# A change to a kernel

A Trainium2 kernel in Tile for eight cores. Each change is traced through the code before it is run; then its result is given, and at the end why.

## The inputs

From the reference program:

~~~python
kernel_name = 'mk_sandwich_d1_jaxref_r8_258cbe'
~~~

The reference program's inputs, by name, type and shape, before any split over the cores:

~~~text
L0_attn_x: bfloat16 [4, 1024, 256]
L0_attn_q_w: bfloat16 [256, 256]
L0_attn_k_w: bfloat16 [256, 256]
L0_attn_v_w: bfloat16 [256, 256]
L0_attn_q_b: bfloat16 [256]
L0_attn_k_b: bfloat16 [256]
L0_attn_v_b: bfloat16 [256]
L0_attn_out_w: bfloat16 [256, 256]
L0_attn_out_b: bfloat16 [256]
L0_ffn_ln1_w: bfloat16 [256]
L0_ffn_ln2_w: bfloat16 [256]
L0_ffn_Wq: bfloat16 [256, 256]
L0_ffn_Wk: bfloat16 [256, 256]
L0_ffn_Wv: bfloat16 [256, 256]
L0_ffn_Wo: bfloat16 [256, 256]
L0_ffn_A: bfloat16 [256, 16]
L0_ffn_B: bfloat16 [16, 1024]
L0_ffn_W_in_base: bfloat16 [1024, 256]
L0_ffn_W_up_base: bfloat16 [1024, 256]
L0_ffn_W_down: bfloat16 [256, 1024]
~~~

## The kernel

This version passes the check below.

~~~python
import numpy as np
import concourse.tile as tile
import concourse.bass as bass
from concourse import mybir
from concourse.libnrt import PhysicalAddress, get_dma_mask_from_physical, logical_to_physical_core_id
F = mybir.ActivationFunctionType
A = mybir.AluOpType
X = mybir.AxisListType
f32, f16, bf16, i32 = mybir.dt.float32, mybir.dt.float16, mybir.dt.bfloat16, mybir.dt.int32
NEG = -1.0e30
MS = 64.0
GROUPS = [list(range(8))]
def input_shard_spec():
    return {"L0_attn_x": (("core_a", "core_b"), None, None)}
def _consts():
    perm = np.zeros((2, 128, 128), np.float16)
    mask = np.zeros((2, 64, 128), np.float32)
    for h in range(2):
        for i in range(64):
            perm[h, 64 * h + i, i] = 1
            perm[h, 64 * (1 - h) + i, 64 + i] = 1
        mask[h, :, :64] = np.where(np.arange(64)[None, :] <= np.arange(64)[:, None], 0.0, NEG)
        mask[h, :, 64:] = 0.0 if h == 1 else NEG
    mask = np.stack([np.tile(m.reshape(2, 32, 128).transpose(1, 0, 2), (4, 1, 1)) for m in mask])
    sel = np.zeros((128, 2, 64), np.float32)
    for p in range(128):
        for b in range(2):
            sel[p, b, 32 * b + p % 32] = 1
    r1 = np.zeros((128, 8, 32), np.float16)
    r2 = np.zeros((128, 8, 32), np.float16)
    fold = np.zeros((128, 128), np.float16)
    for h in range(8):
        for d in range(16):
            r1[h * 16 + d, h, d] = 1
            r2[h * 16 + d, h, d] = 1
            if d < 8:
                r1[h * 16 + d + 8, h, 16 + d] = -1
            else:
                r1[h * 16 + d - 8, h, 16 + d] = 1
    kc = np.zeros((128, 1), np.float32)
    for h in range(4):
        for d in range(16):
            fold[32 * h + d, 32 * h + d] = 1
            fold[32 * h + 16 + d, 32 * h + d] = 1
        kc[32 * h + 16: 32 * h + 18] = -MS
    shn = np.zeros((128, 128), np.float16)
    for h in range(4):
        shn[32 * h:32 * h + 32, 32 * h + 16] = 1.0 / 384
    inv = 1.0 / 10000.0 ** (np.arange(0, 16, 2, dtype=np.float32) / np.float32(16))
    fr = np.arange(1024, dtype=np.float32)[:, None] * inv.astype(np.float32)[None]
    emb = np.concatenate([fr, fr], -1).astype(np.float32)
    cs = np.concatenate([np.cos(emb), np.sin(emb)], -1).T.astype(np.float32)
    rope = np.tile(cs, (4, 1)).reshape(128, 8, 2, 64)
    return perm, mask, sel, r1.reshape(128, 256), r2.reshape(128, 256), fold, shn, kc, np.ascontiguousarray(rope)
def kernel(tc, ins, outs):
    nc = tc.nc
    out = outs[0]
    I = {k: v for k, v in ins.items()}
    PE, ACT, DVE, POOL = nc.tensor, nc.scalar, nc.vector, nc.gpsimd
    perm_n, mask_n, sel_n, r1_n, r2_n, fold_n, shn_n, kc_n, rope_n = _consts()
    perm_d = nc.inline_tensor(perm_n, name="c_perm")
    mask_d = nc.inline_tensor(mask_n, name="c_mask")
    sel_d = nc.inline_tensor(sel_n, name="c_sel")
    r1_d = nc.inline_tensor(r1_n, name="c_r1")
    r2_d = nc.inline_tensor(r2_n, name="c_r2")
    fold_d = nc.inline_tensor(fold_n, name="c_fold")
    shn_d = nc.inline_tensor(shn_n, name="c_shn")
    off_n = np.zeros((128, 1), np.float32)
    off_n[16::32] = -1.5 / 16
    off_d = nc.inline_tensor(off_n, name="c_off")
    kc_d = nc.inline_tensor(kc_n, name="c_kc")
    rope_d = nc.inline_tensor(rope_n, name="c_rope")
    id32_d = nc.inline_tensor(np.eye(128, dtype=np.float32), name="c_id32")
    from contextlib import ExitStack
    with ExitStack() as st:
        cp = st.enter_context(tc.sbuf_pool(name="cp", bufs=1))
        wp = st.enter_context(tc.sbuf_pool(name="wp", bufs=2))
        pp = st.enter_context(tc.sbuf_pool(name="pp", bufs=4))
        sp = st.enter_context(tc.sbuf_pool(name="sp", bufs=4))
        big = st.enter_context(tc.psum_pool(name="big", bufs=2))
        acc = st.enter_context(tc.psum_pool(name="acc", bufs=1))
        fil = st.enter_context(tc.psum_pool(name="fil", bufs=3))
        def C(shape, dt, name, tag=None):
            return cp.tile(shape, dt, name=name, tag=tag or name)
        def BIG(dt=f32, n=1024):
            return big.tile([128, n], dt, name="bg", tag="bg")
        acc_t = acc.tile([128, 2, 256], f32, name="acc_t")
        turn = {"acc": 0}
        def ACC():
            turn["acc"] ^= 1
            return acc_t[:, turn["acc"], :]
        def MIS(dt=f32):
            return fil.tile([128, 512 if dt == f32 else 1024], dt, name="fl", tag="fl")
        def evac(o, i, eng=None):
            if eng == "act":
                nc.scalar.copy(out=o, in_=i)
            else:
                nc.vector.tensor_copy(out=o, in_=i)
        pid = nc.sync.partition_id()
        pid_p = nc.gpsimd.partition_id()
        h = pid % 2
        x_d = I["L0_attn_x"]
        xall = C([128, 8, 256], bf16, "xall")
        xr = x_d[0].rearrange("(s p) d -> p s d", p=128)
        for q in range(4):
            nc.sync.dma_start(out=xall[:, 2 * q:2 * q + 2, :], in_=xr[:, 2 * q:2 * q + 2, :])
        wn = {}
        for nm in ["q", "k", "v", "out"]:
            t = C([128, 2, 256], bf16, "wn_" + nm)
            nc.scalar.dma_start(out=t[:], in_=I[f"L0_attn_{nm}_w"].rearrange("(c p) i -> p c i", p=128))
            wn[nm] = t
        r1 = C([128, 256], f16, "r1"); nc.sync.dma_start(out=r1[:], in_=r1_d[:, :])
        perm = C([128, 128], f16, "perm")
        nc.sync.dma_start(out=perm[:], in_=perm_d[bass.ds(h, 1), :, :].rearrange("a p c -> p (a c)"))
        ident = C([128, 128], f16, "ident"); nc.sync.dma_start(out=ident[:], in_=perm_d[0])
        identb = C([128, 128], bf16, "identb"); nc.vector.tensor_copy(out=identb[:], in_=ident[:])
        rope = C([128, 8, 2, 64], f32, "rope")
        nc.sync.dma_start(out=rope[:, :, 0, :], in_=rope_d[:, :, bass.ds(h, 1), :].rearrange("p s a i -> p s (a i)"))
        nc.sync.dma_start(out=rope[:, :, 1, :], in_=rope_d[:, :, bass.ds(1 - h, 1), :].rearrange("p s a i -> p s (a i)"))
        fold = C([128, 128], f16, "fold"); nc.sync.dma_start(out=fold[:], in_=fold_d[:, :])
        shn = C([128, 128], f16, "shn"); nc.sync.dma_start(out=shn[:], in_=shn_d[:, :])
        mhalf = C([128, 4], f32, "mhalf"); nc.gpsimd.memset(mhalf[:], -0.5)
        off = C([128, 1], f32, "off"); nc.sync.dma_start(out=off[:], in_=off_d[:, :])
        kc = C([128, 1], f32, "kc"); nc.sync.dma_start(out=kc[:], in_=kc_d[:, :])
        bqk = C([128, 2, 2], bf16, "bqk")
        nc.gpsimd.dma_start(out=bqk[:, 0, :], in_=I["L0_attn_q_b"].rearrange("(c p) -> p c", p=128))
        nc.gpsimd.dma_start(out=bqk[:, 1, :], in_=I["L0_attn_k_b"].rearrange("(c p) -> p c", p=128))
        brow = C([1, 2, 256], bf16, "brow")
        nc.gpsimd.dma_start(out=brow[0:1, 0, :], in_=I["L0_attn_v_b"].rearrange("(o d) -> o d", o=1))
        nc.gpsimd.dma_start(out=brow[0:1, 1, :], in_=I["L0_attn_out_b"].rearrange("(o d) -> o d", o=1))
        ones = C([1, 128], bf16, "ones"); nc.gpsimd.memset(ones[:], 1.0)
        id32 = C([128, 128], f32, "id32"); nc.sync.dma_start(out=id32[:], in_=id32_d[:, :])
        xown = C([128, 4, 256], bf16, "xown")
        xh = x_d[0].rearrange("(t s o i) d -> i s t o d", s=2, o=2, i=64)
        for s2 in range(2):
            nc.sync.dma_start(out=xown[64 * s2:64 * s2 + 64, :, :],
                              in_=xh[:, s2, :, bass.ds(h, 1), :].rearrange("i t a d -> i t (a d)"))
        r2 = C([128, 256], f16, "r2"); nc.sync.dma_start(out=r2[:], in_=r2_d[:, :])
        mask = C([128, 2, 128], bf16, "mask")
        nc.gpsimd.dma_start(out=mask[:], in_=mask_d[bass.ds(pid_p % 2, 1), :, :, :].rearrange("a p b c -> p (a b) c"))
        sel = C([128, 2, 64], bf16, "sel"); nc.gpsimd.dma_start(out=sel[:], in_=sel_d[:, :, :])
        for nm in ["Wq", "Wk", "Wv", "Wo"]:
            t = C([128, 2, 256], bf16, "wn_" + nm)
            nc.sync.dma_start(out=t[:], in_=I["L0_ffn_" + nm].rearrange("(c p) i -> p c i", p=128))
            wn[nm] = t
        am = C([128, 2, 16], bf16, "am")
        nc.sync.dma_start(out=am[:], in_=I["L0_ffn_A"].rearrange("(c p) r -> p c r", p=128))
        bm = C([16, 1024], bf16, "bm"); nc.sync.dma_start(out=bm[:], in_=I["L0_ffn_B"][:, :])
        lnw = C([128, 2, 2], bf16, "lnw")
        nc.gpsimd.dma_start(out=lnw[:, 0, :], in_=I["L0_ffn_ln1_w"].rearrange("(c p) -> p c", p=128))
        nc.gpsimd.dma_start(out=lnw[:, 1, :], in_=I["L0_ffn_ln2_w"].rearrange("(c p) -> p c", p=128))
        lnwf = C([128, 2, 2], f32, "lnwf"); nc.gpsimd.tensor_copy(out=lnwf[:], in_=lnw[:])
        win = C([128, 2, 8, 256], bf16, "win")
        for k, nm in enumerate(["W_in_base", "W_up_base"]):
            nc.sync.dma_start(out=win[:, k], in_=I["L0_ffn_" + nm].rearrange("(c p) i -> p c i", p=128))
        wdn = C([128, 2, 1024], bf16, "wdn")
        nc.sync.dma_start(out=wdn[:], in_=I["L0_ffn_W_down"].rearrange("(c p) i -> p c i", p=128))
        CH = ((0, 4), (4, 2), (6, 2))
        aown = [C([128, 2, n, 64], f16, f"aown{c}") for c, (_, n) in enumerate(CH)]
        aoth = [C([128, 2, n, 64], f16, f"aoth{c}") for c, (_, n) in enumerate(CH)]
        gat = [C([128, 8, 256], bf16, f"gat{t}") for t in range(4)]
        for t in gat + aoth:
            nc.gpsimd.memset(t[:], 0.0)
        yout = [C([128, 256], bf16, f"yout{t}") for t in range(4)]
        def rsqrt(y, v):
            n = v.shape[-1]
            b = sp.tile([128, 4], f32, name="rs_b", tag="rs_b")[:, 0:n]
            nc.vector.tensor_scalar(b.bitcast(i32), v.bitcast(i32), 1, None, A.logical_shift_right)
            nc.vector.tensor_scalar(y.bitcast(i32), b.bitcast(i32), -1.0, 1597463007.0, A.mult, A.add)
            for it in range(3):
                nc.vector.tensor_tensor(b, y, y, A.mult)
                nc.vector.scalar_tensor_tensor(b, b, -0.5, v, A.mult, A.mult)
                nc.vector.scalar_tensor_tensor(y, b, 1.5, y, A.add, A.mult)
        def stats(mv, src):
            s6 = sp.tile([128, 6], f32, name="s6", tag="s6")
            nc.vector.bn_stats(s6[:], src)
            nc.vector.bn_aggr(mv, s6[:])
        def wtrans(src, rmat, name, eng, ln=None):
            w = C([128, 2, 512], bf16 if ln is None else f16, name)
            for ic in range(2):
                ps = MIS()
                for oc in range(2):
                    nc.tensor.matmul(ps[:, oc * 256:oc * 256 + 256], src[:, oc, ic * 128:ic * 128 + 128], rmat[:],
                                     start=True, stop=True)
                if ln is None:
                    evac(w[:, ic, :], ps[:, 0:512], eng)
                else:
                    nc.vector.tensor_scalar(w[:, ic, :], ps[:, 0:512], lnwf[:, ln, ic:ic + 1], None, A.mult)
            return w
        def wplain(src, name, eng, ln=None):
            w = C([128, 2, 256], bf16 if ln is None else f16, name)
            ps = MIS(bf16)
            for ic in range(2):
                for oc in range(2):
                    nc.tensor.transpose(ps[:, (ic * 2 + oc) * 128:(ic * 2 + oc + 1) * 128],
                                        src[:, oc, ic * 128:ic * 128 + 128], identb[:])
            if ln is None:
                evac(w[:].rearrange("p a b -> p (a b)"), ps[:, 0:512], eng)
            else:
                for ic in range(2):
                    nc.vector.tensor_scalar(w[:, ic, :], ps[:, ic * 256:ic * 256 + 256], lnwf[:, ln, ic:ic + 1], None,
                                            A.mult)
            return w
        wkT = wtrans(wn["k"], r1, "wkT", "act")
        wqT = wtrans(wn["q"], r1, "wqT", "act")
        bcol = C([128, 2, 4], f32, "bcol")
        ps = MIS()
        for j in range(2):
            for g in range(4):
                nc.tensor.matmul(ps[:, j * 4 + g:j * 4 + g + 1], r1[:, (g % 2) * 128:(g % 2) * 128 + 128],
                                 bqk[:, j, g // 2:g // 2 + 1], start=True, stop=True)
        evac(bcol[:].rearrange("p a b -> p (a b)"), ps[:, 0:8], "act")
        xnT = C([128, 2, 1024], f16, "xnT")
        mv = C([128, 8, 2], f32, "mv")
        rst = C([128, 8], f32, "rst")
        for half in range(2):
            for s in range(4 * half, 4 * half + 4):
                stats(mv[:, s, :], xall[:, s, :])
            hs_ = slice(4 * half, 4 * half + 4)
            va = sp.tile([128, 4], f32, name="va", tag="va")
            nc.vector.tensor_scalar(va[:], mv[:, hs_, 1], 1e-5, None, A.add)
            rsqrt(rst[:, hs_], va[:])
            for s in range(4 * half, 4 * half + 4):
                xn = wp.tile([128, 256], f16, name="xn", tag="xn", bufs=4)
                nc.vector.tensor_scalar(xn[:], xall[:, s, :], mv[:, s, 0:1], rst[:, s:s + 1], A.subtract, A.mult)
                if s % 2 == 0:
                    ps = MIS()
                for c in range(2):
                    nc.tensor.matmul(ps[:, c * 256 + (s % 2) * 128:c * 256 + (s % 2) * 128 + 128],
                                     xn[:, c * 128:c * 128 + 128], perm[:], start=True, stop=True)
                if s % 2 == 1:
                    evac(xnT[:, :, (s - 1) * 128:(s + 1) * 128],
                         ps[:, 0:512].rearrange("p (c t) -> p c t", c=2), "act")
        wvT = wplain(wn["v"], "wvT", "act")
        K1 = C([128, 4, 1024], f16, "K1")
        Q1 = C([128, 4, 512], f16, "Q1")
        V1f = C([128, 8, 288], f16, "V1")
        V1 = V1f[:, :, 0:272].rearrange("p k (h d) -> p k h d", d=17)
        nc.gpsimd.memset(V1f[:, :, 272:288], 0.0)
        nc.gpsimd.memset(V1[:, :, :, 16:17], 1.0)
        xq = xnT[:].rearrange("p c (s o i) -> p c s o i", o=2, i=64)
        def rope_to(dst, ps, bias, tab, shift, eng):
            t = wp.tile([128, 512], f16, name="rt", tag="rt", bufs=3)
            nc.vector.scalar_tensor_tensor(t[:], ps, bias, tab, A.add, A.mult)
            if not shift:
                sq = wp.tile([128, 512], bf16, name="sq", tag="sq")
                nc.gpsimd.tensor_tensor(sq[:], t[:], t[:], A.mult)
            p2 = MIS()[:]
            nc.tensor.matmul(p2, fold[:], t[:], start=True, stop=shift)
            if shift:
                if eng == "act":
                    nc.scalar.activation(dst, p2, F.Identity, bias=kc[:, 0:1])
                else:
                    nc.vector.tensor_scalar(dst, p2, kc[:, 0:1], None, A.add)
            else:
                nc.tensor.matmul(p2, shn[:], sq[:], start=False, stop=True)
                if eng == "act":
                    nc.scalar.activation(dst, p2, F.Identity, bias=off[:, 0:1])
                else:
                    nc.vector.tensor_scalar(dst, p2, off[:, 0:1], None, A.add)
        def projk(g, half, eng=None):
            ps = MIS()
            for c in range(2):
                nc.tensor.matmul(ps[:, 0:512], wkT[:, c, g * 128:g * 128 + 128],
                                 xnT[:, c, half * 512:half * 512 + 512], start=c == 0, stop=c == 1)
            rope_to(K1[:, g, half * 512:half * 512 + 512], ps[:, 0:512], bcol[:, 1, g:g + 1],
                    rope[:].rearrange("p s o i -> p (s o i)")[:, half * 512:half * 512 + 512], True, eng)
        def projq(g, eng=None):
            ps = MIS()
            for c in range(2):
                nc.tensor.matmul(ps[:, 0:512], wqT[:, c, g * 128:g * 128 + 128], xq[:, c, :, 0, :],
                                 start=c == 0, stop=c == 1)
            rope_to(Q1[:, g, :], ps[:, 0:512], bcol[:, 0, g:g + 1], ropeq[:], False, eng)
        ropeq = C([128, 512], f32, "ropeq")
        nc.gpsimd.tensor_copy(out=ropeq[:].rearrange("p (s i) -> p s i", s=8), in_=rope[:, :, 0, :])
        def vproj1(kp, eng=None):
            ps = MIS()
            for k2 in range(2):
                kt = kp * 2 + k2
                for c in range(2):
                    nc.tensor.matmul(ps[:, k2 * 256:k2 * 256 + 256], xnT[:, c, kt * 128:kt * 128 + 128],
                                     wvT[:, c, :], start=c == 0, stop=False)
                nc.tensor.matmul(ps[:, k2 * 256:k2 * 256 + 256], ones[0:1, :], brow[0:1, 0, :],
                                 start=False, stop=True)
            evac(V1[:, kp * 2:kp * 2 + 2, :, 0:16],
                 ps[:, 0:512].rearrange("p (k h d) -> p k h d", k=2, d=16), eng)
        oT1, oT2 = {}, {}
        def warm(bgs, n):
            for i in range(n):
                nc.tensor.matmul(bgs[i % 2][:, 0:512], ident[:], xnT[:, 0, 0:512], start=True, stop=True)
        def attn1_units(cq, g, old=None):
            s0, ns = CH[cq]
            nq = ns * 64
            kpu = 512 // nq
            st_ = {}
            def unit(j):
                pts = []
                def S():
                    if j == 0:
                        st_["ac"] = ACC()
                        if g == 0 and old is None:
                            oT1[cq] = C([128, 4, nq], f32, f"oT1_{cq}")
                    bgs = [BIG(), BIG()]
                    warm(bgs, 1)
                    for k in range(kpu):
                        kt = kpu * j + k
                        for r in range(4):
                            nc.tensor.matmul(bgs[r // 2][:, (r % 2) * 512 + k * nq:(r % 2) * 512 + k * nq + nq],
                                             K1[32 * r:32 * r + 32, g, kt * 128:kt * 128 + 128],
                                             Q1[32 * r:32 * r + 32, g, s0 * 64:s0 * 64 + nq], start=True, stop=True)
                    for bg in bgs:
                        pt = pp.tile([128, 1024], f16, name="p1", tag="p1")
                        nc.scalar.activation(pt[:], bg[:], F.Exp, scale=0.25)
                        pts.append(pt)
                def PV():
                    ac = st_["ac"]
                    for k in range(kpu):
                        kt = kpu * j + k
                        for r in range(4):
                            nc.tensor.matmul(ac[32 * r:32 * r + 32, 0:nq],
                                             V1f[:, kt, 17 * (4 * g + r):17 * (4 * g + r) + 32],
                                             pts[r // 2][:, (r % 2) * 512 + k * nq:(r % 2) * 512 + k * nq + nq],
                                             start=kt == 0, stop=kt == 7)
                    if kt == 7:
                        evac(oT1[cq][:, g, :], ac[:, 0:nq])
                return S, PV
            return [unit(j) for j in range(8 // kpu)]
        def normed(oT, t2, name, flag=None):
            ps = MIS()
            for g in range(4):
                nc.tensor.transpose(ps[:, g * 128:g * 128 + 128], oT[:, g, t2 * 128:t2 * 128 + 128], id32[:])
            p4 = ps[:, 0:512].rearrange("p (h d) -> p h d", d=32)
            if flag is not None:
                c1 = sp.tile([128, 16], f32, name="c1", tag="c1")
                nc.vector.tensor_scalar(c1[:], p4[:, :, 16], 0.01, None, A.is_ge)
                nc.vector.scalar_tensor_tensor(flag, p4[:, :, 16], 60000.0, c1[:], A.is_le, A.mult)
            rc = sp.tile([128, 16], f32, name="rc", tag="rc")
            nc.vector.reciprocal(rc[:], p4[:, :, 16])
            on = wp.tile([128, 256], f16, name="on", tag="on")
            nc.vector.tensor_tensor(on[:].rearrange("p (h d) -> p h d", d=16), p4[:, :, 0:16],
                                    rc[:].unsqueeze(2).to_broadcast([128, 16, 16]), A.mult)
            p2 = MIS(f16)
            for c in range(2):
                nc.tensor.transpose(p2[:, c * 128:c * 128 + 128], on[:, c * 128:c * 128 + 128], ident[:])
            ot = wp.tile([128, 2, 128], f16, name=name, tag=name)
            evac(ot[:].rearrange("p c q -> p (c q)"), p2[:, 0:256])
            return ot
        x1 = C([128, 4, 256], f32, "x1")
        hsn = C([128, 4, 256], f32, "hsn")
        def post1(cq, check=True):
            t0, nt = CH[cq][0] // 2, CH[cq][1] // 2
            P = {}
            def a():
                fl = sp.tile([128, 2, 16], bf16, name="fl", tag="flg") if check else None
                P["ot"] = [normed(oT1[cq], t2, f"ot1{t2}", fl[:, t2, :] if check else None) for t2 in range(nt)]
                if check:
                    ps = MIS()
                    nc.tensor.matmul(ps[0:1, 0:16 * nt], onec[:, 0:1], fl[:, 0:nt, :].rearrange("p t h -> p (t h)"),
                                     start=True, stop=True)
                    cf = sp.tile([1, 1], f32, name="cf", tag="cf")
                    nc.vector.tensor_reduce(cf[:], ps[0:1, 0:16 * nt], X.X, A.add)
                    nc.vector.tensor_copy(out=good[0:1, cq:cq + 1], in_=cf[:])
            def b():
                P["ps"] = MIS()
                P["mv"] = sp.tile([128, 2, 2], f32, name="m1", tag="m1")
                for t2 in range(nt):
                    ps = P["ps"][:, t2 * 256:t2 * 256 + 256]
                    for c in range(2):
                        nc.tensor.matmul(ps, P["ot"][t2][:, c, :], woT[:, c, :], start=c == 0, stop=False)
                    nc.tensor.matmul(ps, ones[0:1, :], brow[0:1, 1, :], start=False, stop=True)
                for t2 in range(nt):
                    stats(P["mv"][:, t2, :], P["ps"][:, t2 * 256:t2 * 256 + 256])
                v = sp.tile([128, 2], f32, name="v1", tag="v1")
                r = sp.tile([128, 2], f32, name="r1", tag="r1")
                nc.vector.tensor_scalar(v[:, 0:nt], P["mv"][:, 0:nt, 1], 1e-5, None, A.add)
                rsqrt(r[:, 0:nt], v[:, 0:nt])
                m2 = sp.tile([128, 2, 2], f32, name="m2", tag="m2")
                for t2 in range(nt):
                    y = wp.tile([128, 256], f32, name="y1", tag="y1")
                    nc.vector.tensor_scalar(y[:], P["ps"][:, t2 * 256:t2 * 256 + 256], P["mv"][:, t2, 0:1],
                                            r[:, t2:t2 + 1], A.subtract, A.mult)
                    nc.vector.tensor_tensor(x1[:, t0 + t2, :], y[:], xown[:, t0 + t2, :], A.add)
                    stats(m2[:, t2, :], x1[:, t0 + t2, :])
                w = sp.tile([128, 2, 2], f32, name="w2", tag="w2")
                q = sp.tile([128, 2, 2], f32, name="q2", tag="q2")
                nc.vector.tensor_scalar(w[:, 0, 0:nt], m2[:, 0:nt, 1], 1e-5, None, A.add)
                nc.vector.tensor_scalar(w[:, 1, 0:nt], m2[:, 0:nt, 1], 1.0 + 1e-6, 1e-11, A.mult, A.add)
                if nt == 1:
                    nc.vector.tensor_copy(out=w[:, :, 1], in_=w[:, :, 0])
                rsqrt(q[:].rearrange("p a t -> p (a t)"), w[:].rearrange("p a t -> p (a t)"))
                P["rr"] = []
                for t2 in range(nt):
                    rr = wp.tile([128, 256], f16, name="rr", tag="rr")
                    nc.vector.tensor_scalar(rr[:], x1[:, t0 + t2, :], m2[:, t2, 0:1], q[:, 1, t2:t2 + 1], A.subtract,
                                            A.mult)
                    P["rr"].append(rr)
                for t2 in range(nt):
                    nc.gpsimd.tensor_scalar(hsn[:, t0 + t2, :], x1[:, t0 + t2, :], m2[:, t2, 0:1], q[:, 0, t2:t2 + 1],
                                            A.subtract, A.mult)
            def c():
                p2 = MIS(f16)
                for t2 in range(nt):
                    for cc_ in range(2):
                        o = cc_ * nt * 128 + t2 * 128
                        nc.tensor.transpose(p2[:, o:o + 128], P["rr"][t2][:, cc_ * 128:cc_ * 128 + 128], ident[:])
                evac(aown[cq][:].rearrange("p c s i -> p (c s i)"), p2[:, 0:256 * nt])
            def d():
                flush()
                rv = nc.values_load(good[0:1, cq:cq + 1], min_val=0, max_val=4096)
                with tc.If(rv < 2048 * nt):
                    redo(cq)
            return [a, b, c] + ([d] if check else [])
        def redo(cq):
            s0, ns = CH[cq]
            for r in range(4):
                nc.sync.dma_start(out=Q1[32 * r + 16:32 * r + 17, :, s0 * 64:(s0 + ns) * 64],
                                  in_=zero[0:1, :, 0:ns * 64])
            for a in range(2):
                for s4 in range(ns):
                    for r in range(4):
                        for b in range(2):
                            max_piece(cq, a, s4, r, b, Q1, K1)
                max_apply(cq, a, Q1)
            for g in range(4):
                for S, PV in attn1_units(cq, g, oT1[cq]):
                    S()
                    PV()
            for f in post1(cq, False):
                f()
        good = C([1, 4], i32, "good")
        zero = C([1, 4, 256], f16, "zero"); nc.gpsimd.memset(zero[:], 0.0)
        onec = C([128, 1], bf16, "onec"); nc.gpsimd.memset(onec[:], 1.0)
        K2 = C([128, 4, 8, 2, 64], f16, "K2")
        Q2 = C([128, 4, 512], f16, "Q2")
        Q2m = C([128, 4, 512], f16, "Q2m")
        Z = [C([128, 2, n, 128], f16, f"Z{c}") for c, (_, n) in enumerate(CH)]
        for z in Z:
            nc.gpsimd.memset(z[:], 0.0)
        M = [C([128, 2, n, 4, 2], f32, f"M{c}") for c, (_, n) in enumerate(CH)]
        def proj2q(cq):
            s0, ns = CH[cq]
            nq = ns * 64
            gn = 512 // nq
            for gp in range(4 // gn):
                ps = MIS()
                for g2 in range(gn):
                    g = gn * gp + g2
                    for c in range(2):
                        nc.tensor.matmul(ps[:, g2 * nq:g2 * nq + nq], wq2T[:, c, g * 128:g * 128 + 128],
                                         aown[cq][:, c].rearrange("p s i -> p (s i)"), start=c == 0, stop=c == 1)
                nc.vector.tensor_copy(out=Q2[:, gn * gp:gn * gp + gn, s0 * 64:s0 * 64 + nq],
                                      in_=ps[:].rearrange("p (g q) -> p g q", g=gn))
        def proj2k(cq, o):
            s0, ns = CH[cq]
            nq = ns * 64
            gn = 512 // nq
            src = (aown, aoth)[o][cq]
            for gp in range(4 // gn):
                ps = MIS()
                for g2 in range(gn):
                    g = gn * gp + g2
                    for c in range(2):
                        nc.tensor.matmul(ps[:, g2 * nq:g2 * nq + nq], wk2T[:, c, g * 128:g * 128 + 128],
                                         src[:, c].rearrange("p s i -> p (s i)"), start=c == 0, stop=c == 1)
                nc.vector.tensor_scalar(K2[:, gn * gp:gn * gp + gn, s0:s0 + ns, o, :],
                                        ps[:].rearrange("p (g s i) -> p g s i", g=gn, i=64), kc[:, 0:1], None, A.add)
        def proj2v(cq):
            s0, ns = CH[cq]
            for kp in range(0, ns, 2):
                ps = MIS()
                for k2 in range(2):
                    for o in range(2):
                        src = (aown, aoth)[o][cq]
                        for c in range(2):
                            nc.tensor.matmul(ps[64 * o:64 * o + 64, k2 * 256:k2 * 256 + 256], src[:, c, kp + k2, :],
                                             wv2T[:, c, :], start=c == 0, stop=c == 1)
                nc.vector.tensor_copy(out=V2[:, s0 + kp:s0 + kp + 2, :, 0:16],
                                      in_=ps[:].rearrange("p (k h d) -> p k h d", k=2, d=16))
        def max_piece(cq, a, s4, r, b, Q=None, K=None):
            s = CH[cq][0] + s4
            n = 512 if Q is not None else min((s + 1) * 128 - b * 512, 512)
            ps = MIS()
            diag = Q is None and s // 4 == b
            for half in range(2):
                g = 2 * a + half
                nc.tensor.matmul(ps[64 * half:64 * half + 64, 0:n],
                                 (Q2 if Q is None else Q)[32 * r:32 * r + 32, g, s * 64:s * 64 + 64],
                                 (K2[32 * r:32 * r + 32, g].rearrange("p s o i -> p (s o i)") if K is None else
                                  K[32 * r:32 * r + 32, g])[:, b * 512:b * 512 + n],
                                 start=True, stop=not diag)
                for q in range(2 if diag else 0):
                    nc.tensor.matmul(ps[64 * half:64 * half + 64, n - 128:n], sel[32 * r:32 * r + 32, q, :],
                                     mask[32 * r:32 * r + 32, q, :], start=False, stop=q == 1)
            nc.vector.tensor_reduce(M[cq][:, a, s4, r, b:b + 1], ps[:, 0:n], X.X, A.max)
        def max_apply(cq, a, Q=None):
            s0, ns = CH[cq]
            nq = ns * 64
            if s0 >= 4 or Q is not None:
                nc.vector.tensor_tensor(M[cq][:, a, :, :, 0], M[cq][:, a, :, :, 0], M[cq][:, a, :, :, 1], A.max)
            zz = Z[cq][:, a].rearrange("p s (r w) -> p s r w", w=32)
            nc.vector.tensor_scalar(M[cq][:, a, :, :, 0], M[cq][:, a, :, :, 0], 1.0 / MS, None, A.mult)
            nc.vector.tensor_copy(out=zz[:, :, :, 16], in_=M[cq][:, a, :, :, 0])
            nc.vector.tensor_tensor(zz[:, :, :, 17], M[cq][:, a, :, :, 0], zz[:, :, :, 16], A.subtract)
            for half in range(2):
                g = 2 * a + half
                ps = MIS()
                for s4 in range(ns):
                    nc.tensor.matmul(ps[:, s4 * 64:s4 * 64 + 64], Z[cq][64 * half:64 * half + 64, a, s4, :],
                                     ident[64 * half:64 * half + 64, 64 * half:64 * half + 64], start=True, stop=True)
                nc.vector.tensor_tensor((Q2m if Q is None else Q)[:, g, s0 * 64:s0 * 64 + nq], ps[:, 0:nq],
                                        (Q2 if Q is None else Q)[:, g, s0 * 64:s0 * 64 + nq], A.add)
        def maxes(cq, a):
            s0, ns = CH[cq]
            fs = [lambda s4=s4, r=r, b=b: max_piece(cq, a, s4, r, b)
                  for s4 in range(ns) for r in range(4) for b in range((s0 + s4) // 4 + 1)]
            return fs + [lambda: max_apply(cq, a)]
        UN = {0: [[0, 1, 3], [2]], 1: [[0, 1, 2, 3], [4, 5]], 2: [[0, 1, 2, 3], [4, 5, 6, 7]]}
        def attn2_units(cq, g):
            s0_, ns = CH[cq]
            last = s0_ + ns
            st_ = {}
            def unit(ui):
                kts = UN[cq][ui]
                offs, tot, pts = [], 0, []
                for kt in kts:
                    s0 = max(kt, s0_)
                    offs.append((kt, tot, s0, (last - s0) * 64))
                    tot += (last - s0) * 64
                def S():
                    if ui == 0:
                        st_["ac"] = ACC()
                        if g == 0:
                            oT2[cq] = C([128, 4, ns * 64], f32, f"oT2_{cq}", f"oT1_{cq}")
                    bgs = [BIG(), BIG()]
                    warm(bgs, 1)
                    for kt, o, s0, n in offs:
                        for r in range(4):
                            nc.tensor.matmul(bgs[r // 2][:, (r % 2) * 512 + o:(r % 2) * 512 + o + n],
                                             K2[32 * r:32 * r + 32, g, kt].rearrange("p o i -> p (o i)"),
                                             Q2m[32 * r:32 * r + 32, g, s0 * 64:s0 * 64 + n],
                                             start=True, stop=kt < s0_)
                        if kt >= s0_:
                            for b in range(2):
                                for r in range(4):
                                    c0 = (r % 2) * 512 + o + 32 * b
                                    nc.tensor.matmul(bgs[r // 2][:, c0:c0 + 32], mask[32 * r:32 * r + 32, b, :],
                                                     sel[32 * r:32 * r + 32, 0, 0:32], start=False, stop=b == 1)
                    for bg in bgs:
                        pt = pp.tile([128, 2, 512], f16, name="p2", tag="p1")
                        nc.scalar.activation(pt[:, :, 0:tot], bg[:].rearrange("p (h c) -> p h c", h=2)[:, :, 0:tot],
                                             F.Exp, scale=0.25)
                        pts.append(pt)
                def PV():
                    ac = st_["ac"]
                    fin = ui == len(UN[cq]) - 1
                    for kt, o, s0, n in offs:
                        c0 = (s0 - s0_) * 64
                        for r in range(4):
                            nc.tensor.matmul(ac[32 * r:32 * r + 32, c0:c0 + n],
                                             V2f[:, kt, 17 * (4 * g + r):17 * (4 * g + r) + 32],
                                             pts[r // 2][:, r % 2, o:o + n], start=kt == 0,
                                             stop=fin and kt == kts[-1])
                    if fin:
                        evac(oT2[cq][:, g, :], ac[:, 0:ns * 64])
                return S, PV
            return [unit(u) for u in range(len(UN[cq]))]
        def ffn(cq):
            s0, ns = CH[cq]
            nq = ns * 64
            nt = nq // 128
            hT = aown[cq]
            S_ = {}
            def hv(c):
                return hT[:, c].rearrange("p s i -> p (s i)")
            def pre():
                S_["ha"] = wp.tile([16, 256], f32, name="ha", tag="ha")
                ps = MIS()
                for c in range(2):
                    nc.tensor.matmul(ps[0:16, 0:nq], am2[:, c, :], hv(c), start=c == 0, stop=c == 1)
                nc.vector.tensor_copy(out=S_["ha"][:, 0:nq], in_=ps[0:16, 0:nq])
            def mod():
                ots = [normed(oT2[cq], t2, f"ot2{t2}") for t2 in range(nt)]
                ps = MIS()
                for t2 in range(nt):
                    for c in range(2):
                        nc.tensor.matmul(ps[0:16, t2 * 128:t2 * 128 + 128], wa[:, c, :], ots[t2][:, c, :],
                                         start=c == 0, stop=c == 1)
                th = wp.tile([16, 256], f32, name="th", tag="th")
                nc.scalar.activation(th[:, 0:nq], ps[0:16, 0:nq], F.Tanh)
                S_["pr"] = wp.tile([16, 256], f16, name="pr", tag="pr")
                nc.vector.tensor_tensor(S_["pr"][:, 0:nq], th[:, 0:nq], S_["ha"][:, 0:nq], A.mult)
                S_["aT"] = wp.tile([128, 8, nq], f16, name="aT", tag=f"aT{nq}", bufs=1)
            fn = 512 // nq
            def gate(fp):
                pk = [MIS(), MIS()]
                for k in range(2):
                    for f2 in range(fn):
                        f = fn * fp + f2
                        o = f2 * nq
                        ps = pk[k]
                        for c in range(2):
                            nc.tensor.matmul(ps[:, o:o + nq], wiT[:, k, c, f * 128:f * 128 + 128], hv(c),
                                             start=c == 0, stop=k == 1 and c == 1)
                        if k == 0:
                            nc.tensor.matmul(ps[:, o:o + nq], bm[:, f * 128:f * 128 + 128], S_["pr"][:, 0:nq],
                                             start=False, stop=True)
                tg = wp.tile([128, 512], f32, name="tg", tag="tg")
                nc.scalar.activation(tg[:], pk[0][:], F.Tanh, scale=0.5)
                nc.vector.scalar_tensor_tensor(tg[:], tg[:], 1.0, pk[0][:], A.add, A.mult)
                nc.vector.tensor_tensor(S_["aT"][:, fn * fp:fn * fp + fn, :].rearrange("p f q -> p (f q)"), tg[:],
                                        pk[1][:], A.mult)
            def down(t2):
                t = s0 // 2 + t2
                ps = MIS()
                for f in range(8):
                    nc.tensor.matmul(ps[:, 0:256], S_["aT"][:, f, t2 * 128:t2 * 128 + 128], wdT[:, f, :],
                                     start=f == 0, stop=f == 7)
                y = wp.tile([128, 256], f32, name="y2", tag="y2")
                nc.vector.tensor_tensor(y[:], ps[:, 0:256], hsn[:, t, :], A.add)
                m3 = sp.tile([128, 2], f32, name="m3", tag="m3")
                stats(m3[:], y[:])
                r4_ = sp.tile([128, 1], f32, name="r4_", tag="r4_")
                v4_ = sp.tile([128, 1], f32, name="v4_", tag="v4_")
                nc.vector.tensor_scalar(v4_[:], m3[:, 1:2], 1e-5, None, A.add)
                rsqrt(r4_[:], v4_[:])
                nc.vector.tensor_scalar(y[:], y[:], m3[:, 0:1], r4_[:], A.subtract, A.mult)
                nc.vector.tensor_tensor(yout[t][:], y[:], x1[:, t, :], A.add)
                gather(t)
                store(t)
            return ([pre, mod] + [lambda fp=fp: gate(fp) for fp in range(8 // fn)] +
                    [lambda t2=t2: down(t2) for t2 in range(nt)])
        cc = st.enter_context(tc.collective(replica_groups=GROUPS,
                                            shared_outs=[t[:] for t in aoth] + [t[:] for t in gat], sems=7))
        def phys(arm, rank):
            lg = arm.logical - arm.logical % 8 + rank
            return logical_to_physical_core_id(lg, arm.node_id_4 & 1, trn_type="TRN2")
        def swap(cq):
            for arm in tc.SwitchCoreId([mybir.EngineType.Pool], n=512):
                me = arm.logical % 8
                dst = phys(arm, me ^ 1)
                pa = PhysicalAddress.from_phys(dst)
                mask_ = get_dma_mask_from_physical(arm.pa.phys, dst)
                cc.remote_dma(aoth[cq][:], aown[cq][:], remote_sem=cc.sems[cq], pid=pa.pnc, routing_id=pa.rid,
                              dma_engine_mask=mask_)
                inc = bin(get_dma_mask_from_physical(dst, arm.pa.phys)).count("1")
                cc.wait_inc(cc.sems[cq], inc, acquire=[aoth[cq][:]])
        def gather(t):
            for arm in tc.SwitchCoreId([mybir.EngineType.Pool], n=512):
                me = arm.logical % 8
                dst = phys(arm, 0)
                pa = PhysicalAddress.from_phys(dst)
                cc.remote_dma(gat[t][:, me, :], yout[t][:], remote_sem=cc.sems[3 + t], pid=pa.pnc,
                              routing_id=pa.rid, dma_engine_mask=get_dma_mask_from_physical(arm.pa.phys, dst))
                if me == 0:
                    inc = sum(bin(get_dma_mask_from_physical(phys(arm, r), dst)).count("1") for r in range(8))
                    cc.wait_inc(cc.sems[3 + t], inc, acquire=[gat[t][:]])
        orr = out.rearrange("b (t s o i) d -> t s i b o d", s=2, o=2, i=64)
        def store(t):
            for s2 in range(2):
                for b in range(4):
                    nc.sync.dma_start(out=orr[t, s2, :, b, :, :], in_=gat[t][64 * s2:64 * s2 + 64, 2 * b:2 * b + 2, :])
        T = {}
        def weave(units, fillers, lead=0):
            n, m = len(units), len(fillers)
            done = 0
            for i, (S, PV) in enumerate(units):
                S()
                if pend:
                    pend.pop()()
                pend.append(PV)
                want = -(-m * (i + 1) // n)
                while done < want:
                    fillers[done]()
                    done += 1
        pend = []
        def flush():
            while pend:
                pend.pop()()
        def w_wo():
            nonlocal woT
            woT = wplain(wn["out"], "woT", None)
        def w_q2():
            nonlocal wq2T
            wq2T = wtrans(wn["Wq"], r2, "wq2T", None, 0)
        def w_k2():
            nonlocal wk2T
            wk2T = wtrans(wn["Wk"], r2, "wk2T", None, 0)
        def w_v2():
            nonlocal wv2T
            wv2T = wplain(wn["Wv"], "wv2T", None, 0)
        def w_a():
            nc.gpsimd.tensor_scalar(am2[:, 0, :], am[:, 0, :], lnwf[:, 1, 0:1], 0.1, A.mult, A.mult)
            nc.gpsimd.tensor_scalar(am2[:, 1, :], am[:, 1, :], lnwf[:, 1, 1:2], 0.1, A.mult, A.mult)
            ps = MIS()
            for c in range(2):
                for oc in range(2):
                    nc.tensor.matmul(ps[:, c * 16:c * 16 + 16], wn["Wo"][:, oc, c * 128:c * 128 + 128], am[:, oc, :],
                                     start=oc == 0, stop=oc == 1)
            evac(wa[:].rearrange("p a b -> p (a b)"), ps[:, 0:32])
        def w_in(k, c):
            ps = MIS(bf16)
            for f in range(8):
                nc.tensor.transpose(ps[:, f * 128:f * 128 + 128], win[:, k, f, c * 128:c * 128 + 128], identb[:])
            nc.vector.tensor_scalar(wiT[:, k, c, :], ps[:, 0:1024], lnwf[:, 1, c:c + 1], None, A.mult)
        def w_dn(c):
            ps = MIS(bf16)
            for f in range(8):
                nc.tensor.transpose(ps[:, f * 128:f * 128 + 128], wdn[:, c, f * 128:f * 128 + 128], identb[:])
            nc.vector.tensor_scalar(wdT[:, :, c * 128:c * 128 + 128], ps[:].rearrange("p (f q) -> p f q", f=8),
                                    0.5, None, A.mult)
        woT = wq2T = wk2T = wv2T = None
        wa = C([128, 2, 16], f16, "wa")
        am2 = C([128, 2, 16], f16, "am2")
        wiT = C([128, 2, 2, 1024], f16, "wiT")
        wdT = C([128, 8, 256], bf16, "wdT")
        V2f = C([128, 8, 288], f16, "V2")
        V2 = V2f[:, :, 0:272].rearrange("p k (h d) -> p k h d", d=17)
        nc.gpsimd.memset(V2f[:, :, 272:288], 0.0)
        nc.gpsimd.memset(V2[:, :, :, 16:17], 1.0)
        projk(0, 0, "act")
        projk(0, 1, "act")
        projq(0, "act")
        def pj(g):
            return [lambda: projk(g, 0), lambda: projk(g, 1), lambda: projq(g)]
        A1 = [[u for g in range(4) for u in attn1_units(c, g)] for c in range(3)]
        A2 = [[u for g in range(4) for u in attn2_units(c, g)] for c in range(3)]
        weave(A1[0][0:4], [lambda kp=kp: vproj1(kp) for kp in range(4)] + pj(1))
        weave(A1[0][4:8], pj(2) + [w_wo])
        weave(A1[0][8:12], pj(3) + [w_q2, w_k2])
        weave(A1[0][12:16], [w_v2, w_a, lambda: w_in(0, 0), lambda: w_in(0, 1)])
        weave(A1[1], post1(0) + [lambda: swap(0), lambda: proj2q(0),
                      lambda: proj2k(0, 0), lambda: proj2k(0, 1), lambda: proj2v(0)])
        weave(A1[2], post1(1) + [lambda: swap(1)] + maxes(0, 0) +
              [lambda: proj2q(1), lambda: proj2k(1, 0), lambda: proj2k(1, 1), lambda: proj2v(1)] + maxes(0, 1))
        flush()
        for f in post1(2):
            f()
        swap(2)
        weave(A2[0], maxes(1, 0) + [lambda: proj2q(2), lambda: proj2k(2, 0), lambda: proj2k(2, 1),
                                    lambda: proj2v(2)] + maxes(1, 1) +
              [lambda: w_in(1, 0), lambda: w_in(1, 1), lambda: w_dn(0), lambda: w_dn(1)])
        weave(A2[1], maxes(2, 0))
        f0 = ffn(0)
        weave(A2[2][0:4], maxes(2, 1) + f0)
        weave(A2[2][4:8], ffn(1))
        flush()
        for f in ffn(2):
            f()
~~~

## The check

Each version is built for the chip and then run in the instruction-level simulator with its race detector on. The run must end, and the outputs must be finite and agree with the reference within bounds. A version can fail by a data race, a semaphore race, a deadlock, NaN or inf, wrong values, a read of memory that it has not written, or a refusal by the build. The simulator fills memory that was never written with NaN and refuses most reads of bytes that still belong to an earlier tile. Tile gives a tile its slot at its first write; tiles of one tag take their slots in the order in which the code first writes them, while other ready work may be reordered; a deadlock over slots is found when the kernel is built. The race detector takes semaphore waits and drains, with what follows from them, as order. Queue order serves between TensorE's matmuls and transposes, except in the row-tile case below; on another engine it does not order a compute instruction's write after an earlier compute instruction's read, whatever the distance. It also counts as data races, when nothing orders them, two engines on one PSUM bank and 32-partition quadrant, reads included; two matmuls from different row tiles of one tiling mode into one bank and quadrant; and two Pool instructions in which different Q7 cores both read or both write the same 16 partitions, the cores being counted from each operand's start partition. A wait on an engine's compute instruction covers its earlier compute instructions. Most reads of SBUF or PSUM bytes last written under another tensor's name are refused, padding included.

## Change 1, to the kernel above

~~~diff
--- before.py
+++ after.py
@@ -159,8 +159,6 @@
         aown = [C([128, 2, n, 64], f16, f"aown{c}") for c, (_, n) in enumerate(CH)]
         aoth = [C([128, 2, n, 64], f16, f"aoth{c}") for c, (_, n) in enumerate(CH)]
         gat = [C([128, 8, 256], bf16, f"gat{t}") for t in range(4)]
-        for t in gat + aoth:
-            nc.gpsimd.memset(t[:], 0.0)
         yout = [C([128, 256], bf16, f"yout{t}") for t in range(4)]
         def rsqrt(y, v):
             n = v.shape[-1]
@@ -244,7 +242,7 @@
             nc.vector.scalar_tensor_tensor(t[:], ps, bias, tab, A.add, A.mult)
             if not shift:
                 sq = wp.tile([128, 512], bf16, name="sq", tag="sq")
-                nc.gpsimd.tensor_tensor(sq[:], t[:], t[:], A.mult)
+                nc.vector.tensor_tensor(sq[:], t[:], t[:], A.mult)
             p2 = MIS()[:]
             nc.tensor.matmul(p2, fold[:], t[:], start=True, stop=shift)
             if shift:
@@ -434,8 +432,6 @@
         Q2 = C([128, 4, 512], f16, "Q2")
         Q2m = C([128, 4, 512], f16, "Q2m")
         Z = [C([128, 2, n, 128], f16, f"Z{c}") for c, (_, n) in enumerate(CH)]
-        for z in Z:
-            nc.gpsimd.memset(z[:], 0.0)
         M = [C([128, 2, n, 4, 2], f32, f"M{c}") for c, (_, n) in enumerate(CH)]
         def proj2q(cq):
             s0, ns = CH[cq]
@@ -722,22 +718,29 @@
         projq(0, "act")
         def pj(g):
             return [lambda: projk(g, 0), lambda: projk(g, 1), lambda: projq(g)]
+        for z in Z + aoth + gat:
+            nc.gpsimd.memset(z[:], 0.0)
         A1 = [[u for g in range(4) for u in attn1_units(c, g)] for c in range(3)]
         A2 = [[u for g in range(4) for u in attn2_units(c, g)] for c in range(3)]
         weave(A1[0][0:4], [lambda kp=kp: vproj1(kp) for kp in range(4)] + pj(1))
         weave(A1[0][4:8], pj(2) + [w_wo])
         weave(A1[0][8:12], pj(3) + [w_q2, w_k2])
         weave(A1[0][12:16], [w_v2, w_a, lambda: w_in(0, 0), lambda: w_in(0, 1)])
-        weave(A1[1], post1(0) + [lambda: swap(0), lambda: proj2q(0),
-                      lambda: proj2k(0, 0), lambda: proj2k(0, 1), lambda: proj2v(0)])
-        weave(A1[2], post1(1) + [lambda: swap(1)] + maxes(0, 0) +
-              [lambda: proj2q(1), lambda: proj2k(1, 0), lambda: proj2k(1, 1), lambda: proj2v(1)] + maxes(0, 1))
-        flush()
-        for f in post1(2):
-            f()
-        swap(2)
-        weave(A2[0], maxes(1, 0) + [lambda: proj2q(2), lambda: proj2k(2, 0), lambda: proj2k(2, 1),
-                                    lambda: proj2v(2)] + maxes(1, 1) +
+        def p2(cq, which):
+            return {"q": [lambda: proj2q(cq)], "k0": [lambda: proj2k(cq, 0)], "k1": [lambda: proj2k(cq, 1)],
+                    "v": [lambda: proj2v(cq)]}[which]
+        P0, P1, P2 = post1(0), post1(1), post1(2)
+        weave(A1[1][0:6], P0[0:3])
+        P0[3]()
+        weave(A1[1][6:8], [lambda: swap(0)] + p2(0, "q") + p2(0, "k0"))
+        m0 = maxes(0, 0) + maxes(0, 1)
+        weave(A1[2][0:6], P1[0:2] + p2(0, "k1") + p2(0, "v") + P1[2:3] + m0[0:12])
+        P1[3]()
+        weave(A1[2][6:8], [lambda: swap(1)] + m0[12:] + p2(1, "q") + p2(1, "k0"))
+        m1 = maxes(1, 0) + maxes(1, 1)
+        weave(A2[0][0:4], P2[0:1] + p2(1, "k1") + P2[1:2] + p2(1, "v") + P2[2:3] + m1[0:6])
+        P2[3]()
+        weave(A2[0][4:8], [lambda: swap(2)] + p2(2, "q") + p2(2, "k0") + m1[6:] + p2(2, "k1") + p2(2, "v") +
               [lambda: w_in(1, 0), lambda: w_in(1, 1), lambda: w_dn(0), lambda: w_dn(1)])
         weave(A2[1], maxes(2, 0))
         f0 = ffn(0)
~~~

### Trace

1. Hunks in order.
 - The early Pool memsets of `gat` and `aoth` go.
 - The `sq` product in `rope_to` moves from Pool to VectorE.
 - The early memsets of `Z` go.
 - `for z in Z + aoth + gat: nc.gpsimd.memset(z[:], 0.0)` appears after `projq(0, "act")`.
 - The weaves are rebuilt. `d` of each `post1` is called outside a weave, each projection becomes a filler through `p2`, and the maxes are split by index into `m0` and `m1`. Buffers touched include `aown`, `aoth`, `K2`, `Q2`, `V2`, `M`, `Z`, `oT1`, `oT2`, PSUM tags `bg` and `fl`, and bank `acc_t`.
 - No tile, tag or semaphore is added; `sems=7` stays.

2. `sq` on VectorE. The instruction reads `t` (f16, SBUF) twice and writes bf16 to SBUF, all from partition 0. It has no PSUM operand and no quadrant mismatch. `t` is written by the VectorE instruction just before it, and Tile tracks that dependency. The reader `nc.tensor.matmul(p2, shn[:], sq[:], ...)` follows. Legal.

3. `Z` memsets. Who reads or writes `Z` first? `max_apply` writes columns 16 and 17 of each 32 and then multiplies all of `Z`. Its first possible call is `redo(0)` inside `P0[3]()`, after the first six units of `A1[1]`. The new memset loop is traced before `A1` is built, so it comes first under the same names. The remaining columns are therefore zero at every reader.

4. Accumulation around `d`. `acc_t` is 2*256*4 = 2048 bytes, one bank, so a redo in the middle of a group would clear bits. Chunk 1 has nq=128 and kpu=4, hence two units per g; six units are three whole groups, and `flush()` emits the last PV before the If. Chunk 2 has nq=128 too, so `A1[2][0:6]` is also three groups. `A2[0]` has two units per g, so `[0:4]` is two groups. No group is open at any of the three `d` calls.

5. Does `a` read a finished `oT1`? The first unit of `A1[1]` runs `S()`, then `pend.pop()()`, which is the last PV of `A1[0]`, and only then fillers. With three fillers and six units, want is 1, 1, 2, 2, 3, 3, so `a` comes after that evac. `A1[2][0:6]` has 2+1+1+1+12 = 17 fillers, want 3 at i=0; pend held the last PV of `A1[1]`, popped first. `A2[0][0:4]` has 11 fillers, again after the pop of the last `A1[2]` PV. All three chunks are read complete.

6. Projections and maxes. `p2(0,"q")` and `k0` follow `swap(0)`; `k1` and `v` follow in `A1[2][0:6]`, with `m0[0:12]` after them. `maxes(0, a)` has 4*4*1+1 = 17 entries, so `m0` is 34 and `m0[12:]` ends in `A1[2][6:8]`, before the first `A2[0]` unit reads `Q2m`. `maxes(1, a)` has 2*4*2+1 = 17; `m1[0:6]` runs after `k1` and `v` of chunk 1, the rest in `A2[0][4:8]`, before `A2[1]`. Chunk 2's projections all lie in `A2[0][4:8]`, before `maxes(2,0)`. A redo of chunk cq writes only `M[cq]` and `Z[cq]`, whose ordinary maxes come later. Reads find their writers.

7. Slots. `P["ot"]` lives from `a` to `b` under `ot1{t2}`; `rr` holds at most two tiles, wp has two bufs, and no other `rr` is made before `c` reads them. `p2(1,"v")` between `b` and `c` takes only `fl`, whose earlier users have finished by then in program order. `oT2[0]` takes tag `oT1_0`, whose last reader is `P0`, long before. No cycle appears. The new name `p2` at kernel level is hidden by locals called `p2` in `rope_to`, `normed` and `c`, which do not need the function.

8. `aown` before the send. `c` writes it, `d` may rewrite it, and `swap(cq)` follows `d` each time. The send does not overtake the repair.

9. `aoth` and `gat`. These are the `shared_outs` of
 `cc = st.enter_context(tc.collective(replica_groups=GROUPS, shared_outs=[t[:] for t in aoth] + [t[:] for t in gat], sems=7))`.
 In the passing text the memsets come before this line; now they come after it. The writers of `aoth[0]` on one core are its own memset and the peer's `cc.remote_dma(aoth[cq][:], aown[cq][:], remote_sem=cc.sems[cq], ...)`. Question: what orders core 1's write into core 0's `aoth[0]` after core 0's memset?

10. Candidate orders for core 0 and core 1.
 - Core 1's own Pool queue holds core 1's memset, which says nothing about core 0.
 - `cc.wait_inc(cc.sems[0], ...)` on core 0 follows arrival of the write; it orders later readers and writers on core 0, not the arriving write.
 - Before `swap(0)` the printed code has no increment from core 0 to core 1.
 - What is left is the collective's own readiness announcement for `shared_outs`. If that is issued on entering the context, it covers the accesses traced before it. The old memsets were among them; the new ones are not.

11. The same for `gat[0]` on core 0 and the write from core 2. Core 2 swaps only with core 3, so not even a swap gives an order between core 0's memset and core 2's `gather`. `cc.sems[3 + t]` again counts arrivals. In simulated time the memsets come far earlier than the sends, so values would probably be right, but the detector takes semaphore order, not elapsed time.

12. The body of `tc.collective` is not printed. Readiness might instead be derived at each send or wait from the last local access, which would close step 9; or entry might object to unwritten tiles, whose slot comes at a first write. The placement of the `shared_outs` argument on the entry favours a signal given there.

13. Weighing. The reordering, the slots, the accumulation groups and the VectorE square hold. The open point is the local memset of memory already offered to peers, with no printed increment between that memset and the remote write. The likeliest failure is an unordered pair, memset against remote DMA, met first at `aoth[0]`. A readiness signal that follows later local writes would let the version pass; a refusal at entry is a smaller possibility.

Verdict before the run: it fails with a data race (chance of passing: 38 in 100).

### Result

The version failed with a data race.

~~~text
concourse.bass_interp.WorkerRaceCondition: Worker process crashed during simulation: 1 (exit code 1), 3 (exit code 1)
Worker 1 raised bass_rust.RaceCondition: Multi-core race on aoth0_198: prior op issued by core 0, current op issued by core 1 (detected on core 0)
WRITE(aoth0_198) without proper synchronization with prior op WRITE(aoth0_198) which is core 0 Pool instruction #26, but this WRITE is only synchronized with core 0 Pool instructions through #4.
Prior Instruction I-403 :  PL Memset wait:S[DMAHOSTGEN0_88]>=16 out=[dt.float16@aoth0_198_set:[[512, 128], [1, 512]]] mode=Const constant=0  update:S[Pool_88]++1 layer=timed_kernel
Current Instruction I-2116 :  PL RemoteDMAHostgenTriggerAnt wait:S[monotonic_255]>=R[Pool_monotonic_255_cnt] out=[dt.float16@aoth0_198_set:[[512, 128], [1, 512]]] in=[dt.float16@aown0_195_set:[[512, 128], [1, 512]]] local_sem_update=SyncUpdate(sync_type='semaphore', id=134, ant_name='DMAHOSTGEN1_88', update_mode='sem-add-imm', update_value=16, update_reg=None) dma_engine_masks=[65535] alu_ops=[0] n_srcs=[1] n_dsts=[1] dst_core_ids=[4] dst_routing_ids=[0] dst_write_sems=[101] dst_write_sem_names=['collective_0_88'] src_core_ids=[256] src_read_sems=[256] src_read_sem_names=['']  layer=timed_kern [cut]
Prior Instruction Traceback:
File "kernel.py", line 722, in kernel
nc.gpsimd.memset(z[:], 0.0)
Current Instruction Traceback:
File "kernel.py", line 735, in kernel
weave(A1[1][6:8], [lambda: swap(0)] + p2(0, "q") + p2(0, "k0"))
File "kernel.py", line 669, in weave
fillers[done]()
File "kernel.py", line 735, in <lambda>
weave(A1[1][6:8], [lambda: swap(0)] + p2(0, "q") + p2(0, "k0"))
~~~

## Why change 1 failed

Another version passed the same check. Against the failing version:

~~~diff
--- before.py
+++ after.py
@@ -625,6 +625,8 @@
                 store(t)
             return ([pre, mod] + [lambda fp=fp: gate(fp) for fp in range(8 // fn)] +
                     [lambda t2=t2: down(t2) for t2 in range(nt)])
+        for t in gat + aoth:
+            nc.gpsimd.memset(t[:], 0.0)
         cc = st.enter_context(tc.collective(replica_groups=GROUPS,
                                             shared_outs=[t[:] for t in aoth] + [t[:] for t in gat], sems=7))
         def phys(arm, rank):
@@ -718,7 +720,7 @@
         projq(0, "act")
         def pj(g):
             return [lambda: projk(g, 0), lambda: projk(g, 1), lambda: projq(g)]
-        for z in Z + aoth + gat:
+        for z in Z:
             nc.gpsimd.memset(z[:], 0.0)
         A1 = [[u for g in range(4) for u in attn1_units(c, g)] for c in range(3)]
         A2 = [[u for g in range(4) for u in attn2_units(c, g)] for c in range(3)]
~~~

The late loop `for z in Z + aoth + gat:` clears `aoth[0]` after `tc.collective(... shared_outs=...)` has already offered it to the peers. On core 0 that memset is Pool instruction #26. Core 1's `swap(0)` then writes the same tile with `cc.remote_dma(aoth[cq][:], aown[cq][:], ...)`, and the message says that write is ordered only after core 0's Pool instructions through #4. No printed count that core 0 sends after #26 is waited for by core 1's send: the one from core 0's own `swap(0)` holds back core 1's later accesses of its own `aoth[0]`, not that send. `cc.wait_inc` on core 0 executes nothing itself; core 0's later reads and writes of the tile in `acquire=` wait for the count, so it cannot order the incoming write after an earlier memset.

The deciding rule, that a local write traced after entry is not covered by what the peer's send waits for unless that send waits for a count ordered after the write, comes from the message together with the version that passed. That the covering signal is given at entry is only likely, because the body of `tc.collective` is not printed.

In the original, the memsets stood before entry. The repair puts them there again (hunk 1) and leaves only `Z` in the late loop (hunk 2). That cures the order rather than hiding it.

In the code the memset stands before all of `A1[0]` and six units of `A1[1]`, long before any send, so on a chip the values would probably be right, but nothing orders core 1's write after core 0's memset.

The trace in hindsight. Steps 9 and 10 decided it and name the reported pair, memset against remote write on `aoth[0]`. They rested partly on the unprinted body of `tc.collective`, as step 12 admitted.

Step 6 is false where it says a redo "writes only `M[cq]` and `Z[cq]`": `redo` also writes `Q1`, `oT1[cq]`, and through `post1(cq, False)` `x1`, `hsn` and `aown[cq]`. Its conclusion about the maxes stands.

The result settles step 12: readiness did not follow the late local write, and entry did not refuse unwritten tiles. Step 11's `gat` fault is not named by the shown message; the passing version does not have it, since `gat` is cleared before entry again.

To carry over. When a local initialisation of a buffer that peers write remotely is moved, check that it is still traced before the collective that lists the buffer in `shared_outs`; a wait on arrival does not order the remote write after it.
